# A change to a kernel

A Trainium2 kernel in raw Bass. Each change is traced through the code before it is run; then its result is given, and at the end why.

## The inputs

The reference program's inputs, by name, type and shape:

~~~text
x: float32 [16, 128, 256]
ctx_2048: float32 [16, 128, 256]
L0_attn_Wq: float32 [256, 256]
L0_attn_bq: float32 [256]
L0_attn_Wk: float32 [64, 256]
L0_attn_bk: float32 [64]
L0_attn_Wv: float32 [64, 256]
L0_attn_bv: float32 [64]
L0_attn_Wo: float32 [256, 256]
L0_attn_bo: float32 [256]
L0_attn_q_gain: float32 [16]
L0_xattn_time_decay: float32 [256]
L0_xattn_time_first: float32 [256]
L0_ffn_up_weight: float32 [1024, 256]
L0_ffn_down_weight: float32 [256, 1024]
L0_ffn_up_scale: float32 [1024]
L0_ffn_down_scale: float32 [256]
L0_ffn_output_scale: float32 [1]
~~~

## The kernel

This version passes the check below. Parts that the changes do not touch are left out, as marked.

~~~python
from contextlib import ExitStack
import numpy as np
import concourse.bass as bass
from concourse import mybir
ALU = mybir.AluOpType
ACT = mybir.ActivationFunctionType
F32 = mybir.dt.float32
F16 = mybir.dt.float16
BF16 = mybir.dt.bfloat16
I32 = mybir.dt.int32
AX_X = mybir.AxisListType.X
B, S, D = 16, 128, 256
H, KVH = 16, 4
HD = D // H
KVD = KVH * HD
NQK = H + KVH
QK = NQK * HD
DFF = 1024
T = 2
PAIRS = B // T
NC = D // 128
NJ = DFF // 128
E = D + 2 * KVD
REP = H // KVH
VW = 32
QTR = 32
BR = 96
HB = REP + 1
BLOCKS = T * HB + T
SEG = S + 1
MASKED = -1e30
RMS_EPS = 1.1920929e-07
LN_EPS = 1e-5
GAIN_LIMIT = 16.0
U_MAX = 60.0
U_MIN = -50.0
K_UP = 20.0
def build(nc, x, xT, ctxT, wqkv, biases, gains, wo, decay_in, first_in, up, down, up_s, down_s, out_s,
          rope_cos, rope_sin, ident_in, out):
    with ExitStack() as ctx:
        def sb(name, shape, dt=F32):
            return ctx.enter_context(nc.sbuf_tensor(name, shape, dt))
        def sem(name):
            return ctx.enter_context(nc.semaphore(name))
        banks = ctx.enter_context(nc.psum_tensor("banks", [128, 8, 512], F32))
        HID_N = 2
        XT_N = 4
        X_N = 3
        CTX_N = 2
        V_N = 4
        SQ_N = 1
        RSC_N = 2
        ROPE_N = 1
        ROT_N = 2
        QN_N = 2
        STACK_N = 3
        ROWS_N = 3
        PROBS_N = 3
        ATT_N = 1
        R1_N = 2
        X1_N = 2
        MV_N = 2
        KE_N = 2
        Z_N = 2
        X2_N = 3
        R3_N = 2
        OUT_N = 2
# ... lines 68 to 73 left out
        dsc_b = sb("dsc_b", [128, D])
# ... lines 75 to 89 left out
        dn_sb = sb("dn_sb", [128, NJ, D], BF16)
# ... lines 91 to 132 left out
        stats = [sb(f"stats{n}", [128, MV_N, T, 3]) for n in range(3)]
        veps = [sb(f"veps{n}", [128, MV_N, T]) for n in range(3)]
# ... lines 135 to 143 left out
        x2 = sb("x2", [128, X2_N, T, D])
# ... lines 145 to 147 left out
        hid_hi = sb("hid_hi", [128, NJ, T * S], F16)
        hid_lo = sb("hid_lo", [128, NJ, T * S], F16)
        r3 = sb("r3", [128, R3_N, T, D])
# ... lines 151 to 169 left out
            x2hi_done=1, x2lo_done=1, hid_done=8, hi0_done=1, hi1_done=1, hi2_done=1, hi3_done=1,
            lo0_done=1, lo1_done=1, lo2_done=1, lo3_done=1,
            o3_done=1, r3_done=1, ag3=1, ve3=1, rs3=1, out_done=2, of1=2, of2=2, of3=2, msq_done=1, vy3_done=1)
        ON = dict(
            qn_done="GGVVGGGV",
            hi_done="AGGGGAGA",
            lo_done="VGVVGGGG",
            stack_done="AVAAAAAA",
            kv_done="VGVVGVGG",
            newt_done="GGGVGGVG",
            guess_done="VVVGGVGV",
            lo2_done="GGGVGGVV",
            r3_done="GGVGVVVV")
        PJ = (0, 2, 4, 0, 2, 0, 6, 2)
        SC = (((2, 6), (2, 4)), ((0, 4), (2, 4)), ((6, 4), (0, 4)), ((2, 4), (6, 4)),
              ((0, 4), (0, 4)), ((4, 2), (2, 4)), ((6, 4), (6, 2)), ((2, 0), (4, 6)))
        PV = ((6, 7), (2, 3), (0, 1), (6, 7), (0, 1), (2, 3), (2, 3), (0, 1))
        AC = (6, 2, 0, 7, 0, 0, 5, 6)
        WO = (6, 2, 1, 6, 4, 4, 3, 3)
        X1 = (3, 6, 6, 6, 4, 2, 6, 5)
        YT = (0, 7, 0, 5, 3, 5, 3, 5)
        X2 = (7, 5, 6, 2, 7, 3, 7, 0)
        DN = (1, 4, 5, 6, 0, 1, 4, 6)
        UP = ((7, 6, 1, 0), (6, 5, 4, 7), (6, 2, 3, 4), (2, 4, 3, 3),
              (7, 2, 0, 1), (4, 7, 5, 6), (4, 7, 5, 6), (7, 5, 1, 7))
        IN_SBUF = ((0, 0, 1, 0), (0, 0, 1, 0), (0, 0, 1, 0), (0, 0, 1, 0),
                   (0, 0, 1, 0), (0, 0, 1, 0), (0, 0, 1, 0), (0, 0, 1, 0))
        LAST_IN_PSUM = (0, 0, 0, 0, 0, 0, 0, 1)
        WHOLE = ()
        FIRST = 2
        first_bank = banks[:, FIRST:FIRST + 2].rearrange("p b f -> p (b f)").bitcast(F16)
        sems = {n: sem(n) for n in names if n not in ON}
        sems.update({n + on: sem(n + on) for n in ON for on in sorted(set(ON[n]))})
        slots = dict(xT_in=XT_N, x_in=X_N, ctx_in=CTX_N, rows_in=ROWS_N, stored=OUT_N)
        moved = {n: [sem(f"{n}{k}") for k in range(slots[n])] for n in slots}
        project_in = [sem(f"project_in{c}") for c in range(NC)]
# ... lines 206 to 235 left out
        dn_ready = sem("dn_ready")
        def signal(name, p):
            return sems[name + ON[name][p]] if name in ON else sems[name]
        def done(eng, name, p, k=None):
            k = names[name] if k is None else k
            before = ON[name][:p].count(ON[name][p]) if name in ON else p
            eng.wait_ge(signal(name, p), before * names[name] + k)
        def turn(name, p):
            return p - 1 if name in ("rows_in", "xT_in") else p
        def arrival(name, p):
            return moved[name][turn(name, p) % slots[name]]
        def landed(eng, name, p):
            eng.wait_ge(arrival(name, p), 16 * (turn(name, p) // slots[name] + 1))
        def hidden(p, n):
            if n in WHOLE:
                return hid[:, p % HID_N]
            if IN_SBUF[p][n]:
                return hid[:, sum(IN_SBUF[q][n] for q in range(p)) % HID_N]
            return banks[:, UP[p][n]].rearrange("p (j s) -> p j s", j=2)
        def down_of(j):
            return dn_f[:, j] if j // 2 in WHOLE else dn_sb[:, j]
        def scaled(p):
            return banks[:, DN[p]].rearrange("p (t d) -> p t d", t=T) if LAST_IN_PSUM[p] else r3[:, p % R3_N]
        def alone(eng):
            eng.nop(nofuse=True)
        gain_loads = [(gain_in[:], gains.partition_broadcast(128))]
        rope_loads = [(cos_sb[:], rope_cos), (sin_sb[:], rope_sin)]
        params = [(tdec[:], decay_in), (tfirst[:], first_in), (ups_sb[:], up_s),
                  (dsc_b[:], down_s.partition_broadcast(128)), (osc_b[:], out_s.partition_broadcast(128))]
        PARAMS = 16 * len(params)
        ROPE_IN = 16 * len(rope_loads)
        GAINS = 7
        WARM = 8
        SMALL = 6
        MASKS = 8
        GUARDS = 3
        block = ctx.enter_context(nc.Block())
        @block.sync
        def _(sp):
            def load_xT(p):
                sp.dma_start(xT_sb[:, p % XT_N], xT[p]).then_inc(arrival("xT_in", p), 16)
            def load_x(p):
                sp.dma_start(x_sb[:, p % X_N], x[p]).then_inc(arrival("x_in", p), 16)
            def load_ctx(p):
                sp.dma_start(ctxT_sb[:, p % CTX_N], ctxT[p]).then_inc(arrival("ctx_in", p), 16)
            def head_rows(p):
                done(sp, "stack_done", p)
                sp.dma_start_transpose(rows[:, p % ROWS_N], stack[:, p % STACK_N].rearrange("p b g r d -> p (b g r d)"))\
                    .then_inc(arrival("rows_in", p), 16)
            def store(p):
                done(sp, "out_done", p)
                sp.dma_start(out[p], outb[:, p % OUT_N]).then_inc(arrival("stored", p), 16)
            for c in range(NC):
                sp.dma_start(xT_sb[:, 0, c], xT[0][:, c]).then_inc(first_xT_in[c], 16)
# ... lines 290 to 347 left out
        def _(pe):
# ... lines 349 to 365 left out
            def first_rows():
                done(pe, "stack_done", 0)
                pe.wait_ge(ident_half, 1)
                for b in range(BLOCKS):
                    mm = nc.tensor.transpose(first_bank[:, b * 128:(b + 1) * 128],
                                             stack[:, 0, b].rearrange("p g r d -> p (g r d)"), id_h[:])
                mm.then_inc(first_tr, 1)
            def rows_there(p):
                if p == 0:
                    pe.wait_ge(first_out, 2)
                else:
                    landed(pe, "rows_in", p)
# ... lines 378 to 422 left out
            def products(p, t):
                done(pe, "probs_done", p, 2 * (t + 1))
                if t == 0:
                    done(pe, "v_out", p)
                    if p == 0:
                        pe.wait_ge(value_ready, 1)
                for g in range(KVH):
                    r = VW * g
                    nc.tensor.matmul(banks[r:r + VW, PV[p][t], :], v_sb[:, p % V_N, t, g, :],
                                     probs[:, (T * p + t) % PROBS_N, g].rearrange("p j s -> p (j s)"),
                                     start=True, stop=True).then_inc(sems["pv_mm"], 1)
            def attention_to_tokens(p, t):
                done(pe, "un_out", p, t + 1)
                if p == 0 and t == 0:
                    pe.wait_ge(ident_done, 16)
                for j in range(REP):
                    mm = nc.tensor.transpose(banks[:, PV[p][t], j * 128:(j + 1) * 128], att_un[:, t, j, :], id_f[:])
                mm.then_inc(sems["un_tr"], 1)
            def attention_to_channels(p):
                done(pe, "att_done", p)
                a = att[:, p % ATT_N].rearrange("p t h d -> p t (h d)")
                for c in range(NC):
                    for t in range(T):
                        mm = nc.tensor.transpose(banks[:, AC[p], (2 * c + t) * 128:(2 * c + t + 1) * 128],
                                                 a[:, t, c * 128:(c + 1) * 128], id_f[:])
                mm.then_inc(sems["attT_tr"], 1)
            def project_out(p):
                done(pe, "attT_out", p)
                if p == 0:
                    pe.wait_ge(wo_in, 16)
                    pe.wait_ge(bias_out_ready, 4)
                nc.tensor.matmul(banks[:, WO[p]], ones_b[:], bias_rows[:, E:E + D].unsqueeze(1).to_broadcast([BR, T, D]),
                                 start=True, stop=False)
                for t in range(T):
                    for c in range(NC):
                        mm = nc.tensor.matmul(banks[:, WO[p], t * D:(t + 1) * D], attT_sb[:, c, t, :], wo_sb[:, c, :],
                                              start=False, stop=(t == T - 1 and c == NC - 1))
                mm.then_inc(sems["wo_mm"], 1)
            def x1_to_channels(p):
                done(pe, "x1_done", p)
                for c in range(NC):
                    for t in range(T):
                        mm = nc.tensor.transpose(banks[:, X1[p], (2 * c + t) * 128:(2 * c + t + 1) * 128],
                                                 x1[:, p % X1_N, t, c * 128:(c + 1) * 128], id_f[:])
                mm.then_inc(sems["x1T_tr"], 1)
            def mixed_to_tokens(p):
                done(pe, "ny_done", p)
                for t in range(T):
                    for c in range(NC):
                        mm = nc.tensor.transpose(banks[:, YT[p], t * D + c * 128:t * D + (c + 1) * 128], ny[:, c, t, :],
                                                 id_f[:])
                mm.then_inc(sems["ny_tr"], 1)
            def x2_to_channels(p):
                done(pe, "x2_done", p)
                for c in range(NC):
                    for t in range(T):
                        mm = nc.tensor.transpose(banks[:, X2[p], (2 * c + t) * 128:(2 * c + t + 1) * 128],
                                                 x2[:, p % X2_N, t, c * 128:(c + 1) * 128], id_f[:])
                mm.then_inc(sems["x2T_tr"], 1)
            def ffn_up(p, n):
                if n == 0:
                    done(pe, "x2hi_done", p)
                    if p == 0:
                        pe.wait_ge(up_ready, 1)
                done(pe, "x2lo_done", p)
                for s in range(2):
                    j = 2 * n + s
                    m = 0
                    for c in range(NC):
                        for part in (x2hi, x2lo):
                            mm = nc.tensor.matmul(banks[:, UP[p][n], s * T * S:(s + 1) * T * S],
                                                  up_sb[:, c, j * 128:(j + 1) * 128],
                                                  part[:, c, :, :].rearrange("p t s -> p (t s)"),
                                                  start=(m == 0), stop=(m == 2 * NC - 1))
                            m += 1
                mm.then_inc(sems["up_mm"], 1)
            def ffn_down(p, n):
                if n in WHOLE:
                    done(pe, "hid_done", p, 2 * n + 2)
                else:
                    done(pe, f"hi{n}_done", p)
                    done(pe, f"lo{n}_done", p)
                if p == 0 and n == 0:
                    pe.wait_ge(dn_ready, NJ)
                for s in range(2):
                    j = 2 * n + s
                    for t in range(T):
                        parts = [hidden(p, n)[:, s]] if n in WHOLE else [hid_hi[:, j], hid_lo[:, j]]
                        for m, part in enumerate(parts):
                            mm = nc.tensor.matmul(banks[:, DN[p], t * D:(t + 1) * D], part[:, t * S:(t + 1) * S],
                                                  down_of(j), start=(j == 0 and t == 0 and m == 0),
                                                  stop=(j == NJ - 1 and t == T - 1 and m == len(parts) - 1))
                mm.then_inc(sems["dn_mm"], 1)
            pe.wait_ge(idle_ready, 1)
            for k in range(WARM):
                nc.tensor.matmul(banks[:, PJ[0]], idle[:, 0:128], idle[:], start=True, stop=True)
            project(0)
            project(1)
            pe.wait_ge(masks_ready, MASKS)
            pe.wait_ge(guard_ready, GUARDS)
            pe.wait_ge(gain_ready, GAINS)
            plain = pe.value_load(flags[0:1, 0:1], min_val=0, max_val=1)
            def from_scores(guarded):
                project(2)
                done(pe, "rot_done", 0)
                project(3)
# ... lines 529 to 761 left out
                x2_to_channels(7)
                ffn_down(6, 0)
                ffn_down(6, 1)
                ffn_up(7, 0)
                done(pe, "hid_done", 6, 6)
                ffn_up(7, 1)
                done(pe, "o3_done", 5)
                ffn_up(7, 2)
                ffn_down(6, 2)
                ffn_down(6, 3)
                done(pe, "lo0_done", 7)
                ffn_up(7, 3)
                ffn_down(7, 0)
                ffn_down(7, 1)
                ffn_down(7, 2)
                ffn_down(7, 3)
            with pe.If(plain):
                from_scores(False)
            with pe.Else():
                from_scores(True)
        @block.scalar
        def _(act):
            for c in range(NC):
                act.dma_start(wqkv_sb[:, c], wqkv[:, c]).then_inc(project_in[c], 16)
            for dst, src in gain_loads:
                act.dma_start(dst, src).then_inc(gains_in, 16)
            act.dma_start(bias_in[:, E:E + D], biases[E:E + D].partition_broadcast(BR)).then_inc(bias_out_in, 16)
            nc.scalar.preload_act_table_set("natural_log_exp_and_others")
            def masks():
                act.wait_ge(masks_made, 2)
                for u in range(4):
                    r = QTR * u
                    nc.scalar.activation(masked[r:r + QTR], masked_f[r:r + QTR, u], ACT.Copy).then_inc(masks_ready, 1)
                    nc.scalar.activation(later[r:r + QTR], later_f[r:r + QTR, u], ACT.Copy).then_inc(masks_ready, 1)
            def decay_rates():
                act.wait_ge(params_in, PARAMS)
                nc.scalar.activation(tdec2[:], tdec[:], ACT.Exp).then_inc(rates_ready, 1)
                act.wait_ge(rates_ready, 1)
                nc.scalar.activation(tdec[:], tdec2[:], ACT.Exp, scale=-1.0).then_inc(rates_ready, 1)
            def now_gains():
                act.wait_ge(small_ready, SMALL)
                nc.scalar.activation(now_gain[:], u_clip[:], ACT.Exp).then_inc(now_ready, 1)
            def up_signs():
                act.wait_ge(up_in, 16)
                nc.scalar.activation(up_sb[:], up_f[:], ACT.Sign).then_inc(up_ready, 1)
            def down_signs():
                act.wait_ge(down_in, 16)
                nc.scalar.activation(dn_f[:], dn_f[:], ACT.Sign).then_inc(dn_signs, 1)
            def down_weights():
                act.wait_ge(dn_signs, 1)
                act.wait_ge(small_ready, SMALL)
                for j in range(NJ):
                    nc.scalar.activation(down_of(j), dn_f[:, j], ACT.Copy, scale=ups_pow[:, j:j + 1]).then_inc(dn_ready, 1)
            def squares(p):
                done(act, "qkv_mm", p)
                nc.scalar.activation(sq[:, p % SQ_N].rearrange("p (t h) d -> p t (h d)", t=T), banks[:, PJ[p]:PJ[p] + T, 0:QK],
                                     ACT.Square, scale=HD ** -0.5).then_inc(sems["sq_done"], 1)
            def take_values(p):
                done(act, "qkv_mm", p)
                nc.scalar.activation(v_sb[:, p % V_N, :, :, 0:HD],
                                     banks[:, PJ[p]:PJ[p] + T, QK:E].rearrange("p t (g d) -> p t g d", g=KVH),
                                     ACT.Copy).then_inc(sems["v_out"], 1)
            def mean_log(p):
                done(act, "ssum_done", p)
                if p == 0:
                    act.wait_ge(eps_ready, 3)
                nc.scalar.activation(lnms[:], ssum[:], ACT.Ln, bias=rms_eps[:, 0:1]).then_inc(sems["ln_rms"], 1)
            def first_root(p):
                done(act, "ln_rms", p)
                nc.scalar.activation(y0[:], lnms[:], ACT.Exp, scale=-0.5).then_inc(sems["y0_done"], 1)
            def high_heads(p):
                done(act, "qn_done", p)
                nc.scalar.activation(stack[:, p % STACK_N, 0:T * HB, :, 0, :].rearrange("p b g d -> p (b g) d"),
                                     qn[:, p % QN_N], ACT.Copy).then_inc(signal("hi_done", p), 1)
            def swap_keys(p):
                done(act, "lo_done", p)
                done(act, "hi_done", p)
                k = stack[:, p % STACK_N, 0:T * HB].rearrange("p (t b) g r d -> p t b g r d", t=T)[:, :, REP]
                for to, of in ((0, 1), (1, 0)):
                    nc.scalar.activation(stack[:, p % STACK_N, T * HB:BLOCKS, :, to, :], k[:, :, :, of, :], ACT.Copy)\
                        .then_inc(signal("stack_done", p), 1)
            def first_rows_out():
                act.wait_ge(first_tr, 1)
                half = 8
                nc.scalar.activation(rows[:, 0, 0:half].rearrange("p b s -> p (b s)"), first_bank[:, 0:half * 128], ACT.Copy)\
                    .then_inc(first_out, 1)
            def exps(p, t, h):
                done(act, "scores_mm", p, KVH * (t + 1))
                b = SC[p][t][h]
                nc.scalar.activation(probs[:, (T * p + t) % PROBS_N, 2 * h:2 * h + 2].rearrange("p n j s -> p n (j s)"),
                                     banks[:, b:b + 2], ACT.Exp).then_inc(sems["probs_done"], 1)
            def take_products(p, t):
                done(act, "pv_mm", p, KVH * (t + 1))
                nc.scalar.activation(att_un[:, t].rearrange("p j s -> p (j s)"), banks[:, PV[p][t]], ACT.Copy)\
                    .then_inc(sems["un_out"], 1)
            def take_channels(p):
                done(act, "attT_tr", p)
                nc.scalar.activation(attT_sb[:].rearrange("p c t s -> p (c t s)"), banks[:, AC[p]], ACT.Copy)\
                    .then_inc(sems["attT_out"], 1)
            def keys(p):
                done(act, "x1T_tr", p)
                if p == 0:
                    act.wait_ge(small_ready, SMALL)
                for c in range(NC):
                    nc.scalar.activation(ke[:, p % KE_N, c, 1, :, 0:S], banks[:, X1[p], c * T * S:(c + 1) * T * S]
                                         .rearrange("p (t s) -> p t s", t=T), ACT.Exp, bias=k_bias[:, c:c + 1])\
                        .then_inc(sems["ek_done"], 1)
            def log_den(p):
                done(act, "ratio_done", p)
                nc.scalar.activation(newt[:], ratio[:, :, 1], ACT.Ln).then_inc(sems["ln_done"], 1)
            def first_rec(p):
                done(act, "ln_done", p)
                nc.scalar.activation(rec0[:], newt[:], ACT.Exp, scale=-1.0).then_inc(sems["rec0_done"], 1)
            def high_x2(p):
                done(act, "x2T_tr", p)
                nc.scalar.activation(x2hi[:].rearrange("p c t s -> p (c t s)"), banks[:, X2[p]], ACT.Copy)\
                    .then_inc(sems["x2hi_done"], 1)
            def relu(p, n):
                done(act, "up_mm", p, n + 1)
                if p == 0 and n == 0:
                    act.wait_ge(small_ready, SMALL)
                for s in range(2):
                    j = 2 * n + s
                    nc.scalar.activation(hidden(p, n)[:, s], banks[:, UP[p][n], s * T * S:(s + 1) * T * S],
                                         ACT.Relu, scale=ups_man[:, j:j + 1]).then_inc(sems["hid_done"], 1)
            def high_bits(p, n):
                done(act, "hid_done", p, 2 * n + 2)
                nc.scalar.activation(hid_hi[:, 2 * n:2 * n + 2], hidden(p, n), ACT.Copy)\
                    .then_inc(signal(f"hi{n}_done", p), 1)
            def normed(n, p):
                done(act, f"rs{n + 1}", p)
                done(act, f"of{n + 1}", p)
                rows_of, to, name = ((r1[:, p % R1_N], x1[:, p % X1_N], "x1_done"), (z[:, p % Z_N], x2[:, p % X2_N], "x2_done"),
                                     (r3[:, p % R3_N], outb[:, p % OUT_N], "out_done"))[n]
                for t in range(T):
                    nc.scalar.activation(to[:, t], rows_of[:, t, :], ACT.Identity, bias=offset[n][:, p % MV_N, t:t + 1],
                                         scale=rstd[n][:, p % MV_N, t:t + 1]).then_inc(signal(name, p), 1)
# ... lines 899 to 1128 left out
            done(act, "dn_mm", 6, 1)
            high_bits(7, 0)
            relu(7, 1)
            done(act, "dn_mm", 6, 2)
            high_bits(7, 1)
            done(act, "lo2_done", 6)
            relu(7, 2)
            done(act, "dn_mm", 6, 3)
            high_bits(7, 2)
            relu(7, 3)
            done(act, "dn_mm", 6)
            high_bits(7, 3)
        @block.gpsimd
        def _(pool):
            def small_tables():
                nc.gpsimd.memset(half_neg[:], -0.5).then_inc(eps_ready, 1)
                nc.gpsimd.memset(rms_eps[:], RMS_EPS).then_inc(eps_ready, 1)
                nc.gpsimd.memset(zero[:], 0.0).then_inc(eps_ready, 1)
            def value_ones():
                nc.gpsimd.memset(v_sb[:].rearrange("p n t g d -> p (n t g) d")[:, :, HD:VW], 1.0).then_inc(value_ready, 1)
            def mask_tables():
                pool.wait_ge(eps_ready, 3)
                nc.gpsimd.affine_select(out=tables[:, 0:512], in_=zero[:].to_broadcast([128, 512]),
                                        compare_op=ALU.is_ge, fill=pool.to_reg(MASKED),
                                        base=-1, pattern=[[QTR, 4], [0, REP], [1, QTR]], channel_multiplier=-1)\
                    .then_inc(masks_made, 1)
                nc.gpsimd.affine_select(out=later_f.rearrange("p u h s -> p (u h s)"), in_=zero[:].to_broadcast([128, 16 * S]),
                                        compare_op=ALU.is_ge, fill=pool.to_reg(1.0),
                                        base=0, pattern=[[-QTR, 4], [QTR, 4], [-1, S]], channel_multiplier=1)\
                    .then_inc(masks_made, 1)
            def scan_pads():
                nc.gpsimd.memset(ke[:].rearrange("p b c a t s -> p (b c a t) s")[:, :, S:SEG], 0.0).then_inc(pads_ready, 1)
                nc.gpsimd.memset(state[:, 0:1], 0.0).then_inc(pads_ready, 1)
                nc.gpsimd.memset(shift[:], 0.0).then_inc(pads_ready, 1)
            def half_identity():
                pool.wait_ge(ident_done, 16)
                nc.gpsimd.tensor_copy(id_h[:], id_f[:]).then_inc(ident_half, 1)
            def split_out_biases():
                pool.wait_ge(bias_out_in, 16)
                rows_of, rest, to = bias_in[:, E:E + D], bias_rest[:, E:E + D], bias_rows[:, E:E + D]
                nc.gpsimd.tensor_copy(to, rows_of).then_inc(bias_out_ready, 1)
                pool.wait_ge(bias_out_ready, 1)
                nc.gpsimd.tensor_tensor(rest, rows_of, to, ALU.subtract).then_inc(bias_out_ready, 1)
                pool.wait_ge(bias_out_ready, 2)
                nc.gpsimd.tensor_copy(to[0:64], rest[0:64]).then_inc(bias_out_ready, 1)
                pool.wait_ge(bias_out_ready, 3)
                nc.gpsimd.tensor_tensor(to[0:32], rest[0:32], to[0:32], ALU.subtract).then_inc(bias_out_ready, 1)
            def guard_tables():
                pool.wait_ge(pads_ready, 3)
                pool.wait_ge(ident_done, 16)
                nc.gpsimd.affine_select(out=maskq_f.rearrange("p j s -> p (j s)"), in_=zero[:].to_broadcast([128, REP * S]),
                                        compare_op=ALU.is_ge, fill=pool.to_reg(MASKED),
                                        base=0, pattern=[[0, REP], [-1, S]], channel_multiplier=1)\
                    .then_inc(guard_ready, 1)
                nc.gpsimd.tensor_copy(id_b[:], id_f[:]).then_inc(guard_ready, 1)
                pool.wait_ge(guard_ready, 2)
                nc.gpsimd.tensor_copy(maskq_sb[:], maskq_f).then_inc(guard_ready, 1)
            def decays():
                pool.wait_ge(rates_ready, 2)
                for c in range(NC):
                    nc.gpsimd.tensor_copy(dec_sb[:, c].rearrange("p a t s -> p (a t s)"),
                                          tdec[:, c:c + 1].to_broadcast([128, 2 * T * SEG])).then_inc(decay_ready, 1)
                pool.wait_ge(decay_ready, 2)
                nc.gpsimd.memset(dec_sb[:].rearrange("p c a t s -> p (c a t) s")[:, :, S:SEG], 0.0).then_inc(decay_ready, 1)
            def inverse_root(n, p):
                done(pool, f"ag{n + 1}", p)
                if p == 0 and n == 0:
                    pool.wait_ge(eps_ready, 3)
                alone(pool)
                nc.gpsimd.tensor_scalar(veps[n][:, p % MV_N], stats[n][:, p % MV_N, :, 2], 1.0 / D, LN_EPS, ALU.mult, ALU.add)\
                    .then_inc(sems[f"ve{n + 1}"], 1)
            def root(n, p):
                done(pool, f"ve{n + 1}", p)
                nc.gpsimd.tensor_tensor(rstd[n][:, p % MV_N], veps[n][:, p % MV_N], half_neg[:], ALU.pow)\
                    .then_inc(sems[f"rs{n + 1}"], 1)
            def scale_heads(p):
                done(pool, "rscale_done", p)
                done(pool, "rot_done", p)
                nc.gpsimd.tensor_tensor(qn[:, p % QN_N], rot[:, p % ROT_N], rscale[:, p % RSC_N].unsqueeze(2)
                                        .to_broadcast([128, T * NQK, HD]), ALU.mult).then_inc(signal("qn_done", p), 1)
            def high_heads(p):
                done(pool, "qn_done", p)
                nc.gpsimd.tensor_copy(stack[:, p % STACK_N, 0:T * HB, :, 0, :].rearrange("p b g d -> p (b g) d"),
                                      qn[:, p % QN_N]).then_inc(signal("hi_done", p), 1)
            def low_heads(p):
                done(pool, "hi_done", p)
                heads = stack[:, p % STACK_N, 0:T * HB].rearrange("p b g r d -> p (b g) r d")
                nc.gpsimd.tensor_tensor(heads[:, :, 1], qn[:, p % QN_N], heads[:, :, 0], ALU.subtract)\
                    .then_inc(signal("lo_done", p), 1)
            def keys_by_context(p):
                landed(pool, "ctx_in", p)
                done(pool, "ek_done", p)
                k = ke[:, p % KE_N]
                nc.gpsimd.tensor_tensor(k[:, :, 0, :, 0:S], k[:, :, 1, :, 0:S], ctxT_sb[:, p % CTX_N], ALU.mult)\
                    .then_inc(signal("kv_done", p), 1)
            def den_by_rec(p):
                done(pool, "rec0_done", p)
                nc.gpsimd.tensor_tensor(newt[:], ratio[:, :, 1], rec0[:], ALU.mult).then_inc(signal("newt_done", p), 1)
            def num_by_rec(p):
                done(pool, "rec0_done", p)
                nc.gpsimd.tensor_tensor(ratio[:, :, 0], ratio[:, :, 0], rec0[:], ALU.mult).then_inc(signal("guess_done", p), 1)
            def low_bits(p, n):
                done(pool, f"hi{n}_done", p)
                nc.gpsimd.tensor_tensor(hid_lo[:, 2 * n:2 * n + 2], hidden(p, n),
                                        hid_hi[:, 2 * n:2 * n + 2], ALU.subtract).then_inc(signal(f"lo{n}_done", p), 1)
            def add_out(p):
                done(pool, "o3_done", p)
                nc.gpsimd.tensor_tensor(r3[:, p % R3_N], r3[:, p % R3_N], x2[:, p % X2_N], ALU.add)\
                    .then_inc(signal("r3_done", p), 1)
            nc.gpsimd.memset(idle[:], 0.0).then_inc(idle_ready, 1)
            small_tables()
# ... lines 1240 to 1316 left out
            den_by_rec(7)
            low_bits(5, 2)
            inverse_root(1, 7)
            root(1, 7)
            inverse_root(2, 3)
            root(2, 3)
            inverse_root(2, 4)
            root(2, 4)
            inverse_root(2, 5)
            root(2, 5)
            inverse_root(2, 6)
            root(2, 6)
            inverse_root(2, 7)
            root(2, 7)
        @block.vector
        def _(dve):
            nc.vector.memset(ones_b[:], 0.0).then_inc(bias_ones, 1)
            dve.wait_ge(bias_ones, 1)
            for r in (0, 32, 64):
                nc.vector.memset(ones_b[r:r + 1], 1.0).then_inc(bias_ones, 1)
            def split(a, b, landing, ready):
                dve.wait_ge(landing, 16)
                nc.vector.tensor_copy(bias_rows[:, a:b], bias_in[:, a:b]).then_inc(ready, 1)
                dve.wait_ge(ready, 1)
                nc.vector.tensor_tensor(bias_rest[:, a:b], bias_in[:, a:b], bias_rows[:, a:b], ALU.subtract).then_inc(ready, 1)
                dve.wait_ge(ready, 2)
                nc.vector.tensor_copy(bias_rows[0:64, a:b], bias_rest[0:64, a:b]).then_inc(ready, 1)
                dve.wait_ge(ready, 3)
                nc.vector.tensor_tensor(bias_rows[0:32, a:b], bias_rest[0:32, a:b], bias_rows[0:32, a:b], ALU.subtract)\
                    .then_inc(ready, 1)
            def split_biases():
                split(0, E, bias_in_done, bias_ready)
            def gains_constants():
                nc.vector.memset(gain_b[:], -0.5).then_inc(gain_ready, 1)
                dve.wait_ge(gains_in, 16)
                nc.vector.tensor_tensor(gain_sq[:], gain_in[:], gain_in[:], ALU.mult).then_inc(gain_ready, 1)
                dve.wait_ge(gain_ready, 2)
                nc.vector.tensor_reduce(gain_top[:], gain_sq[:], AX_X, ALU.max).then_inc(gain_ready, 1)
                nc.vector.tensor_scalar(gain_b[:, :, 0:H], gain_in[:].unsqueeze(1).to_broadcast([128, T, H]),
                                        -0.5 * HD ** -0.5, None, ALU.mult).then_inc(gain_ready, 1)
                dve.wait_ge(gain_ready, 4)
                nc.vector.tensor_scalar(small_f[:], gain_top[:], GAIN_LIMIT * GAIN_LIMIT, None, ALU.is_le)\
                    .then_inc(gain_ready, 1)
                dve.wait_ge(gain_ready, 5)
                nc.vector.tensor_scalar(flags[:, 0:1], small_f[:], 0.5, None, ALU.is_gt).then_inc(gain_ready, 1)
                nc.vector.tensor_scalar(flags[:, 1:2], small_f[:], 0.5, None, ALU.is_lt).then_inc(gain_ready, 1)
            def small_constants():
                dve.wait_ge(params_in, PARAMS)
                nc.vector.tensor_scalar(u_clip[:], tfirst[:], U_MAX, U_MIN, ALU.min, ALU.max).then_inc(small_ready, 1)
                nc.vector.tensor_scalar(ups_pow[:].bitcast(I32), ups_sb[:].bitcast(I32), 0x7F800000, None,
                                        ALU.bitwise_and).then_inc(small_ready, 1)
                nc.vector.tensor_scalar(ups_man[:].bitcast(I32), ups_sb[:].bitcast(I32), -0x7F800001, 0x3F800000,
                                        ALU.bitwise_and, ALU.bitwise_or).then_inc(small_ready, 1)
                nc.vector.tensor_scalar(dsc_b[:], dsc_b[:], osc_b[:, 0:1], None, ALU.mult).then_inc(small_ready, 1)
                dve.wait_ge(small_ready, 4)
                nc.vector.tensor_scalar(u_rest[:], u_clip[:], -1.0, K_UP, ALU.mult, ALU.add).then_inc(small_ready, 1)
                dve.wait_ge(small_ready, 5)
                nc.vector.tensor_scalar(k_bias[:], u_rest[:], K_UP, None, ALU.min).then_inc(small_ready, 1)
            def row_maxima(p):
                a = SC[p][0][0]
                for n in range(T * KVH):
                    done(dve, "rows_mm", p, n + 1)
                    nc.vector.tensor_reduce(row_max[:, n], banks[:, a].rearrange("p (j s) -> p j s", j=REP), AX_X,
                                            ALU.max).then_inc(sems["rows_max"], 1)
                done(dve, "max_tr", p)
                nc.vector.tensor_scalar(shift[0:T * H], banks[0:T * H, a + 1, 0:S], -1.0, None, ALU.mult)\
                    .then_inc(sems["shift_done"], 1)
            def head_sums(p):
                done(dve, "sq_done", p)
                nc.vector.tensor_reduce(ssum[:], sq[:, p % SQ_N], AX_X, ALU.add).then_inc(sems["ssum_done"], 1)
            def newton_rms(p):
                done(dve, "y0_done", p)
                if p == 0:
                    dve.wait_ge(gain_ready, GAINS)
                nc.vector.tensor_tensor(ysq[:], y0[:], y0[:], ALU.mult).then_inc(signal("ysq_done", p), 1)
                done(dve, "ysq_done", p)
                nc.vector.scalar_tensor_tensor(vy[:], ssum[:], RMS_EPS, ysq[:], ALU.add, ALU.mult)\
# ... lines 1394 to 1398 left out
                nc.vector.tensor_tensor(rscale[:, p % RSC_N], ny0[:], gain_b[:].rearrange("p t h -> p (t h)"), ALU.mult)\
                    .then_inc(signal("rscale_done", p), 1)
            def rope_sines(p):
                done(dve, "qkv_mm", p)
# ... lines 1403 to 1413 left out
            def rope_cosines(p):
                done(dve, "sin_done", p)
                q = banks[:, PJ[p]:PJ[p] + T, 0:QK].rearrange("p t (h d) -> p t h d", d=HD)
                nc.vector.tensor_tensor(q, q, cos_sb[:].unsqueeze(1).unsqueeze(1).to_broadcast([128, T, NQK, HD]), ALU.mult)\
                    .then_inc(sems["cos_done"], 1)
            def rope_sum(p):
                done(dve, "cos_done", p)
                done(dve, "sin_done", p)
                nc.vector.tensor_tensor(rot[:, p % ROT_N].rearrange("p (t h) d -> p t (h d)", t=T),
                                        banks[:, PJ[p]:PJ[p] + T, 0:QK],
                                        rope_b[:, p % ROPE_N].rearrange("p (t h) d -> p t (h d)", t=T), ALU.add)\
                    .then_inc(sems["rot_done"], 1)
            def first_rows_out():
                dve.wait_ge(first_tr, 1)
                half = 8
                nc.vector.tensor_copy(rows[:, 0, half:BLOCKS].rearrange("p b s -> p (b s)"),
                                      first_bank[:, half * 128:BLOCKS * 128]).then_inc(first_out, 1)
            def scale_heads(p):
                done(dve, "rscale_done", p)
                done(dve, "rot_done", p)
                nc.vector.tensor_tensor(qn[:, p % QN_N], rot[:, p % ROT_N], rscale[:, p % RSC_N].unsqueeze(2)
                                        .to_broadcast([128, T * NQK, HD]), ALU.mult).then_inc(signal("qn_done", p), 1)
            def low_heads(p):
                done(dve, "hi_done", p)
                heads = stack[:, p % STACK_N, 0:T * HB].rearrange("p b g r d -> p (b g) r d")
                nc.vector.tensor_tensor(heads[:, :, 1], qn[:, p % QN_N], heads[:, :, 0], ALU.subtract)\
                    .then_inc(signal("lo_done", p), 1)
            def swap_keys(p):
                done(dve, "lo_done", p)
                done(dve, "hi_done", p)
                k = stack[:, p % STACK_N, 0:T * HB].rearrange("p (t b) g r d -> p t b g r d", t=T)[:, :, REP]
                for to, of in ((0, 1), (1, 0)):
                    nc.vector.tensor_copy(stack[:, p % STACK_N, T * HB:BLOCKS, :, to, :], k[:, :, :, of, :])\
                        .then_inc(signal("stack_done", p), 1)
            def attend_norm(p):
                done(dve, "un_tr", p)
                o = banks[:, PV[p][0]:PV[p][0] + T].rearrange("p t (j g d) -> p (t j) g d", j=REP, g=KVH)
                nc.vector.reciprocal(prec[:].rearrange("p t (j g) -> p (t j) g", j=REP), o[:, :, :, HD])\
                    .then_inc(sems["prec_done"], 1)
                done(dve, "prec_done", p)
                nc.vector.tensor_tensor(att[:, p % ATT_N].rearrange("p t (j g) d -> p (t j) g d", j=REP), o[:, :, :, 0:HD],
                                        prec[:].rearrange("p t (j g) -> p (t j) g", j=REP).unsqueeze(3)
                                        .to_broadcast([128, T * REP, KVH, HD]), ALU.mult).then_inc(sems["att_done"], 1)
            def residual(p):
                done(dve, "wo_mm", p)
                landed(dve, "x_in", p)
                nc.vector.tensor_tensor(r1[:, p % R1_N].rearrange("p t d -> p (t d)"), banks[:, WO[p]],
                                        x_sb[:, p % X_N].rearrange("p t d -> p (t d)"), ALU.add).then_inc(sems["r1_done"], 1)
            def moments(n, p):
                done(dve, ("r1_done", "z_done", "r3_done")[n], p)
                rows_of = (r1[:, p % R1_N], z[:, p % Z_N], r3[:, p % R3_N])[n]
                nc.vector.bn_stats(stats[n][:, p % MV_N].rearrange("p t k -> p (t k)"), rows_of.rearrange("p t d -> p d t"))\
                    .then_inc(sems[f"ag{n + 1}"], 1)
            def offsets(n, p):
                done(dve, f"rs{n + 1}", p)
                nc.vector.scalar_tensor_tensor(offset[n][:, p % MV_N], stats[n][:, p % MV_N, :, 1], -1.0, rstd[n][:, p % MV_N],
                                               ALU.mult, ALU.mult).then_inc(signal(f"of{n + 1}", p), T)
            def normed(n, p):
                done(dve, f"rs{n + 1}", p)
                rows_of, to, name = ((r1[:, p % R1_N], x1[:, p % X1_N], "x1_done"), (z[:, p % Z_N], x2[:, p % X2_N], "x2_done"),
                                     (r3[:, p % R3_N], outb[:, p % OUT_N], "out_done"))[n]
                for t in range(T):
                    nc.vector.tensor_scalar(to[:, t], rows_of[:, t, :], stats[n][:, p % MV_N, t, 1:2], rstd[n][:, p % MV_N, t:t + 1],
                                            ALU.subtract, ALU.mult).then_inc(signal(name, p), 1)
            W = NC * T * SEG
            def scan(p):
                done(dve, "kv_done", p)
                if p == 0:
                    dve.wait_ge(decay_ready, 3)
                    dve.wait_ge(pads_ready, 3)
                nc.vector.tensor_tensor_scan(state[:, 1:2 * W + 1], dec_sb[:].rearrange("p c a t s -> p (c a t s)"),
                                             ke[:, p % KE_N].rearrange("p c a t s -> p (c a t s)"), 0.0, ALU.mult, ALU.add)\
                    .then_inc(sems["scan_done"], 1)
            def mix(p):
                done(dve, "scan_done", p)
                if p == 0:
                    dve.wait_ge(now_ready, 1)
                for c in range(NC):
                    nc.vector.scalar_tensor_tensor(
                        ratio[:, c].rearrange("p a t s -> p (a t) s"),
                        ke[:, p % KE_N, c].rearrange("p a t s -> p (a t) s")[:, :, 0:S], now_gain[:, c:c + 1],
                        state[:, 0:2 * W].rearrange("p (c n s) -> p c n s", c=NC, s=SEG)[:, c, :, 0:S],
                        ALU.mult, ALU.add).then_inc(sems["ratio_done"], 1)
            def keys_by_context(p):
                landed(dve, "ctx_in", p)
                done(dve, "ek_done", p)
                k = ke[:, p % KE_N]
                nc.vector.tensor_tensor(k[:, :, 0, :, 0:S], k[:, :, 1, :, 0:S], ctxT_sb[:, p % CTX_N], ALU.mult)\
                    .then_inc(signal("kv_done", p), 1)
            def den_by_rec(p):
                done(dve, "rec0_done", p)
                nc.vector.tensor_tensor(newt[:], ratio[:, :, 1], rec0[:], ALU.mult).then_inc(signal("newt_done", p), 1)
            def num_by_rec(p):
                done(dve, "rec0_done", p)
                nc.vector.tensor_tensor(ratio[:, :, 0], ratio[:, :, 0], rec0[:], ALU.mult).then_inc(signal("guess_done", p), 1)
            def refine(p):
                done(dve, "newt_done", p)
                done(dve, "guess_done", p)
                nc.vector.scalar_tensor_tensor(ny[:], newt[:], 2.0, ratio[:, :, 0], ALU.subtract, ALU.mult)\
                    .then_inc(sems["ny_done"], 1)
            def add_mixed(p):
                done(dve, "ny_tr", p)
                done(dve, "x1_done", p)
                nc.vector.tensor_tensor(z[:, p % Z_N].rearrange("p t d -> p (t d)"), x1[:, p % X1_N].rearrange("p t d -> p (t d)"),
                                        banks[:, YT[p]], ALU.subtract).then_inc(sems["z_done"], 1)
            def low_x2(p):
                done(dve, "x2hi_done", p)
                nc.vector.tensor_tensor(x2lo[:].rearrange("p c t s -> p (c t s)"), banks[:, X2[p]],
                                        x2hi[:].rearrange("p c t s -> p (c t s)"), ALU.subtract)\
                    .then_inc(sems["x2lo_done"], 1)
            def low_bits(p, n):
                done(dve, f"hi{n}_done", p)
                nc.vector.tensor_tensor(hid_lo[:, 2 * n:2 * n + 2], hidden(p, n),
                                        hid_hi[:, 2 * n:2 * n + 2], ALU.subtract).then_inc(signal(f"lo{n}_done", p), 1)
            def scale_out(p):
                done(dve, "dn_mm", p)
                nc.vector.tensor_tensor(scaled(p), banks[:, DN[p]].rearrange("p (t d) -> p t d", t=T),
                                        dsc_b[:].unsqueeze(1).to_broadcast([128, T, D]), ALU.mult)\
                    .then_inc(sems["o3_done"], 1)
            def add_out(p):
                done(dve, "o3_done", p)
                nc.vector.tensor_tensor(r3[:, p % R3_N], scaled(p), x2[:, p % X2_N], ALU.add)\
                    .then_inc(signal("r3_done", p), 1)
            split_biases()
            gains_constants()
            head_sums(0)
            rope_sines(0)
            rope_cosines(0)
            rope_sum(0)
            newton_rms(0)
            done(dve, "rot_done", 0)
            rope_sines(1)
            done(dve, "rscale_done", 0)
            head_sums(1)
            rope_cosines(1)
# ... lines 1549 to 1764 left out
            low_bits(6, 2)
            low_bits(6, 3)
            moments(2, 5)
            landed(dve, "stored", 2)
            normed(2, 4)
            low_bits(7, 0)
            done(dve, "out_done", 4)
            scale_out(6)
            low_bits(7, 1)
            low_bits(7, 2)
            add_out(6)
            low_bits(7, 3)
            landed(dve, "stored", 3)
            normed(2, 5)
            moments(2, 6)
            scale_out(7)
            done(dve, "out_done", 5)
            add_out(7)
            landed(dve, "stored", 4)
            normed(2, 6)
            moments(2, 7)
            landed(dve, "stored", 5)
            normed(2, 7)
def kernel(x, ctx_2048, L0_attn_Wq, L0_attn_bq, L0_attn_Wk, L0_attn_bk, L0_attn_Wv, L0_attn_bv, L0_attn_Wo,
           L0_attn_bo, L0_attn_q_gain, L0_xattn_time_decay, L0_xattn_time_first, L0_ffn_up_weight,
           L0_ffn_down_weight, L0_ffn_up_scale, L0_ffn_down_scale, L0_ffn_output_scale):
    import concourse.bacc as bacc
    from concourse.bass_utils import run_bass_kernel_spmd
    def a(v):
        return np.asarray(v)
    order = np.arange(H).reshape(KVH, REP).transpose(1, 0).reshape(H)
    wq = a(L0_attn_Wq).reshape(H, HD, D)[order].reshape(D, D)
    bq = a(L0_attn_bq).reshape(H, HD)[order].reshape(D)
    def chunked(w):
        return np.ascontiguousarray(w.reshape(-1, 128, w.shape[1]).transpose(1, 0, 2))
    def to_channels(v):
        return np.ascontiguousarray(a(v).reshape(PAIRS, T, S, NC, 128).transpose(0, 4, 3, 1, 2))
    inv_freq = (np.float32(1.0) / np.float32(10000.0) ** (np.arange(0, HD, 2, dtype=np.float32) / np.float32(HD)))
    freqs = np.outer(np.arange(S, dtype=np.float32), inv_freq.astype(np.float32)).astype(np.float32)
    cos, sin = np.cos(freqs), np.sin(freqs)
    arrays = {
        "x": np.ascontiguousarray(a(x).reshape(PAIRS, T, S, D).transpose(0, 2, 1, 3)),
        "xT": to_channels(x),
        "ctxT": to_channels(ctx_2048),
        "wqkv": chunked(np.concatenate([wq, a(L0_attn_Wk), a(L0_attn_Wv)]).T),
        "biases": np.concatenate([bq, a(L0_attn_bk), a(L0_attn_bv), a(L0_attn_bo)]),
        "gains": a(L0_attn_q_gain)[order],
        "wo": chunked(a(L0_attn_Wo).T.reshape(H, HD, D)[order].reshape(D, D)),
        "decay_in": np.ascontiguousarray(a(L0_xattn_time_decay).reshape(NC, 128).T),
        "first_in": np.ascontiguousarray(a(L0_xattn_time_first).reshape(NC, 128).T),
        "up": chunked(a(L0_ffn_up_weight).T),
        "down": chunked(a(L0_ffn_down_weight).T),
        "up_s": np.ascontiguousarray(a(L0_ffn_up_scale).reshape(NJ, 128).T),
        "down_s": a(L0_ffn_down_scale),
        "out_s": a(L0_ffn_output_scale),
        "rope_cos": np.concatenate([cos, cos], 1).astype(np.float32),
        "rope_sin": np.concatenate([sin, -sin], 1).astype(np.float32),
        "ident_in": np.eye(128, dtype=np.float32),
    }
    nc = bacc.Bacc("TRN2", target_bir_lowering=False, num_devices=1)
    args = [nc.dram_tensor(f"{n}_dram", v.shape, F32, kind="ExternalInput").ap() for n, v in arrays.items()]
    result = nc.dram_tensor("out_dram", (PAIRS, S, T, D), F32, kind="ExternalOutput").ap()
    build(nc, *args, result)
    r = run_bass_kernel_spmd(nc, [{f"{n}_dram": v for n, v in arrays.items()}], core_ids=[0])
    got = r.results[0]["out_dram"]
    return np.ascontiguousarray(got.reshape(PAIRS, S, T, D).transpose(0, 2, 1, 3)).reshape(B, S, D)
~~~

## The check

Each version is built for the chip and then run in the instruction-level simulator with its race detector on. The run must end, and the outputs must be finite and agree with the reference within bounds. A version can fail by a data race, a semaphore race, a deadlock, NaN or inf, wrong values, a read of memory that it has not written, or a refusal by the build. The simulator fills memory that was never written with NaN and refuses most reads of bytes that still belong to an earlier tile.

## Change 1, to the kernel above

~~~diff
--- before.py
+++ after.py
@@ -179,7 +179,9 @@
             newt_done="GGGVGGVG",
             guess_done="VVVGGVGV",
             lo2_done="GGGVGGVV",
-            r3_done="GGVGVVVV")
+            r3_done="GGVGVVVV",
+            out_done="VVVVVAVV",
+            of3="VVVVVAVV")
         PJ = (0, 2, 4, 0, 2, 0, 6, 2)
         SC = (((2, 6), (2, 4)), ((0, 4), (2, 4)), ((6, 4), (0, 4)), ((2, 4), (6, 4)),
               ((0, 4), (0, 4)), ((4, 2), (2, 4)), ((6, 4), (6, 2)), ((2, 0), (4, 6)))
@@ -190,6 +192,7 @@
         YT = (0, 7, 0, 5, 3, 5, 3, 5)
         X2 = (7, 5, 6, 2, 7, 3, 7, 0)
         DN = (1, 4, 5, 6, 0, 1, 4, 6)
+        LAST_DN = (6, 2)
         UP = ((7, 6, 1, 0), (6, 5, 4, 7), (6, 2, 3, 4), (2, 4, 3, 3),
               (7, 2, 0, 1), (4, 7, 5, 6), (4, 7, 5, 6), (7, 5, 1, 7))
         IN_SBUF = ((0, 0, 1, 0), (0, 0, 1, 0), (0, 0, 1, 0), (0, 0, 1, 0),
@@ -256,6 +259,8 @@
             return dn_f[:, j] if j // 2 in WHOLE else dn_sb[:, j]
         def scaled(p):
             return banks[:, DN[p]].rearrange("p (t d) -> p t d", t=T) if LAST_IN_PSUM[p] else r3[:, p % R3_N]
+        def last_down(t):
+            return banks[:, LAST_DN[t], t * D:(t + 1) * D]
         def alone(eng):
             eng.nop(nofuse=True)
         gain_loads = [(gain_in[:], gains.partition_broadcast(128))]
@@ -513,6 +518,17 @@
                                                   down_of(j), start=(j == 0 and t == 0 and m == 0),
                                                   stop=(j == NJ - 1 and t == T - 1 and m == len(parts) - 1))
                 mm.then_inc(sems["dn_mm"], 1)
+            def last_ffn_down(p, n):
+                done(pe, f"hi{n}_done", p)
+                done(pe, f"lo{n}_done", p)
+                for t in range(T):
+                    for s in range(2):
+                        j = 2 * n + s
+                        for m, part in enumerate((hid_hi[:, j], hid_lo[:, j])):
+                            mm = nc.tensor.matmul(last_down(t), part[:, t * S:(t + 1) * S], dn_sb[:, j],
+                                                  start=(j == 0 and m == 0), stop=(j == NJ - 1 and m == 1))
+                    if n == NJ // 2 - 1 or t == T - 1:
+                        mm.then_inc(sems["dn_mm"], 1)
             pe.wait_ge(idle_ready, 1)
             for k in range(WARM):
                 nc.tensor.matmul(banks[:, PJ[0]], idle[:, 0:128], idle[:], start=True, stop=True)
@@ -771,10 +787,10 @@
                 ffn_down(6, 3)
                 done(pe, "lo0_done", 7)
                 ffn_up(7, 3)
-                ffn_down(7, 0)
-                ffn_down(7, 1)
-                ffn_down(7, 2)
-                ffn_down(7, 3)
+                last_ffn_down(7, 0)
+                last_ffn_down(7, 1)
+                last_ffn_down(7, 2)
+                last_ffn_down(7, 3)
             with pe.If(plain):
                 from_scores(False)
             with pe.Else():
@@ -1138,6 +1154,8 @@
             relu(7, 3)
             done(act, "dn_mm", 6)
             high_bits(7, 3)
+            landed(act, "stored", 3)
+            normed(2, 5)
         @block.gpsimd
         def _(pool):
             def small_tables():
@@ -1326,7 +1344,6 @@
             root(2, 5)
             inverse_root(2, 6)
             root(2, 6)
-            inverse_root(2, 7)
             root(2, 7)
         @block.vector
         def _(dve):
@@ -1460,10 +1477,14 @@
                 nc.vector.tensor_tensor(r1[:, p % R1_N].rearrange("p t d -> p (t d)"), banks[:, WO[p]],
                                         x_sb[:, p % X_N].rearrange("p t d -> p (t d)"), ALU.add).then_inc(sems["r1_done"], 1)
             def moments(n, p):
-                done(dve, ("r1_done", "z_done", "r3_done")[n], p)
+                done(dve, ("r1_done", "z_done", "r3_done")[n], p, T if n == 2 and p == PAIRS - 1 else None)
                 rows_of = (r1[:, p % R1_N], z[:, p % Z_N], r3[:, p % R3_N])[n]
                 nc.vector.bn_stats(stats[n][:, p % MV_N].rearrange("p t k -> p (t k)"), rows_of.rearrange("p t d -> p d t"))\
                     .then_inc(sems[f"ag{n + 1}"], 1)
+            def variances(n, p):
+                done(dve, f"ag{n + 1}", p)
+                nc.vector.tensor_scalar(veps[n][:, p % MV_N], stats[n][:, p % MV_N, :, 2], 1.0 / D, LN_EPS, ALU.mult, ALU.add)\
+                    .then_inc(sems[f"ve{n + 1}"], 1)
             def offsets(n, p):
                 done(dve, f"rs{n + 1}", p)
                 nc.vector.scalar_tensor_tensor(offset[n][:, p % MV_N], stats[n][:, p % MV_N, :, 1], -1.0, rstd[n][:, p % MV_N],
@@ -1533,6 +1554,13 @@
             def add_out(p):
                 done(dve, "o3_done", p)
                 nc.vector.tensor_tensor(r3[:, p % R3_N], scaled(p), x2[:, p % X2_N], ALU.add)\
+                    .then_inc(signal("r3_done", p), 1)
+            def scale_half(p, t):
+                done(dve, "dn_mm", p, NJ // 2 + t)
+                nc.vector.tensor_tensor(last_down(t), last_down(t), dsc_b[:], ALU.mult).then_inc(sems["o3_done"], 1)
+            def add_half(p, t):
+                done(dve, "o3_done", p, 1 + t)
+                nc.vector.tensor_tensor(r3[:, p % R3_N, t], last_down(t), x2[:, p % X2_N, t], ALU.add)\
                     .then_inc(signal("r3_done", p), 1)
             split_biases()
             gains_constants()
@@ -1774,15 +1802,17 @@
             low_bits(7, 2)
             add_out(6)
             low_bits(7, 3)
-            landed(dve, "stored", 3)
-            normed(2, 5)
+            offsets(2, 5)
             moments(2, 6)
-            scale_out(7)
+            scale_half(7, 0)
+            scale_half(7, 1)
             done(dve, "out_done", 5)
-            add_out(7)
+            add_half(7, 0)
+            add_half(7, 1)
+            moments(2, 7)
+            variances(2, 7)
             landed(dve, "stored", 4)
             normed(2, 6)
-            moments(2, 7)
             landed(dve, "stored", 5)
             normed(2, 7)
 def kernel(x, ctx_2048, L0_attn_Wq, L0_attn_bq, L0_attn_Wk, L0_attn_bk, L0_attn_Wv, L0_attn_bv, L0_attn_Wo,
~~~

### Trace

1. The diff, hunk by hunk.
   - `ON` gains `out_done="VVVVVAVV"` and `of3="VVVVVAVV"`: each splits into V and A semaphores.
   - `LAST_DN = (6, 2)` and `last_down(t)`: bank 6 columns 0:256, bank 2 columns 256:512.
   - PE `last_ffn_down` replaces `ffn_down(7, 0..3)`; it touches `dn_mm`.
   - ACT ends with `landed(act, "stored", 3)` and `normed(2, 5)`; this reads `r3`, `rstd[2]`, `offset[2]` and writes `outb` slot 1.
   - Pool loses `inverse_root(2, 7)` and keeps `root(2, 7)`.
   - DVE: `moments` waits for T increments at the last pair; new `variances`, `scale_half`, `add_half`.
   - DVE tail: `offsets(2, 5)` replaces `normed(2, 5)`, the halves replace `scale_out(7)`/`add_out(7)`, and `moments(2, 7)` and `variances(2, 7)` precede `normed(2, 6)`.

2. Are the split counts right? For `out_done`, p=4 on V waits 4*2+2=10; p=5 on A waits 0+2=2; p=6 on V waits 5*2+2=12; p=7 waits 14. DVE normalizes 0-4, 6 and 7 by this table, giving 10, 12, 14; ACT's two activations give A=2. `store` goes through `done`, so it follows the names. For `of3`, `offsets(2, 5)` adds T=2 to `of3A`, and ACT waits 0+2. The counts agree.

3. Is bank 2 free when PE starts t=1 of pair 7? Printed users late in the tables include PJ[7]=2, SC[7][0][0]=2, PV[6][0]=2, X1[5]=2 and UP[4][1]=2. The scores read by `exps(7,0,0)` are covered because `products` waits on `probs_done`; `attend_norm(6)` is covered by `attention_to_channels` waiting `att_done`. UP[6] is (4,7,5,6) and UP[7] is (7,5,1,7), so neither uses bank 2. Bank 6 was DN[7] already; `ffn_up(6, 3)` used it, and `ffn_down(6, 3)` waits `lo3_done` before `last_ffn_down` begins. Both banks are free.

4. Accumulation groups. For t=0 the order is j=0 hi (start), j=0 lo, j=1 hi, j=1 lo, on to j=7 lo (stop), with n=0..3. For t=1 the same happens in bank 2. The Trainium skill's PSUM page says a first matmul clears bits over the whole bank of its quadrants; with one group per bank, neither start harms the other. No group is cut.

5. `dn_mm` counts. `names["dn_mm"]` is not printed, but `done(act, "dn_mm", 6, 1)` through 3 and one increment per n give 4 per pair. Pairs 0-6 reach 28. For pair 7, n=0,1,2 increment only at t=1: 29, 30, 31. At n=3, t=0 gives 32 and t=1 gives 33. `scale_half(7, 0)` waits 28+4+0=32 and `scale_half(7, 1)` waits 33. While DVE works on bank 6, PE writes bank 2, so no bank collision follows.

6. Operand legality of the halves. `scale_half` has one PSUM input and SBUF `dsc_b`, with fp32 output to PSUM. `add_half` has one PSUM input and SBUF `x2`. Both obey the rule of at most one PSUM tensor input on VectorE. Shapes are [128, 256] throughout. `o3_done` goes 8, 9 and the waits are 7+1 and 7+2. `r3_done` V has four earlier pairs (2, 4, 5, 6), so the increments give 5 and 6, and `moments(2, 7)` waits 4+2=6.

7. Does `add_half(7, t)` overwrite `r3` slot 1 while ACT still reads pair 5? `done(dve, "out_done", 5)` waits for ACT's two completions and precedes both adds. The scaling ahead of that wait writes PSUM only. ACT's `stored` wait is 16*(3//2+1)=32 on slot 1; that store finished outb slot 1's earlier contents. Closed.

8. `offset[2]` slot 1 is written by `offsets(2, 5)` as -mean*rstd after `rs3>=6`; ACT reads it after `of3A>=2`. The allocation of `offset` is left out and cannot be judged. Identity with that bias and scale computes the same normalization.

9. Slot reuse at index 1 of `stats[2]`, `veps[2]`, `rstd[2]`. `moments(2, 7)` overwrites stats after DVE saw `rs3>=6`, which follows Pool's reading for pair 5. `variances(2, 7)` overwrites veps slot 1 after the same wait, so `root(2, 5)` is done reading. Pool's `root(2, 7)` overwrites rstd slot 1 after `ve3>=8`; if that wait needs DVE's increment, it lies behind `out_done` 5, so ACT has finished. The memory slots are safe provided the `ve3` count is sound.

10. Is the `ve3` count sound with two writers? Pool's `inverse_root` does `.then_inc(sems[f"ve{n + 1}"], 1)`, and so does DVE's `variances(2, 7)`. `ve3` is not in `ON`, so it is one semaphore. After pairs 0-5 its value is 6. Pool then issues `inverse_root(2, 6)` after `ag3>=7`, and `root(2, 6)` waits `ve3>=7`. DVE adds another 1 for pair 7.

11. Does anything place Pool's pair-6 increment, or the wait for 7, before DVE's increment? After `moments(2, 6)`, DVE's waits are `dn_mm` 32 and 33 (PE, fed by pair-7 high and low parts), `o3_done` (DVE), `out_doneA` (ACT, which needs `rs3` 6, `of3A`, `stored` 3), `r3_done` (DVE), and `ag3>=8` (DVE). `rs3>=6` proves pair 5 only. Pair-7 low parts shown in DVE's tail precede `moments(2, 6)`, so PE's final counts do not lead back to Pool's work on `ag3>=7`.

12. The first DVE wait that depends on pair 6 at Pool is `rs3>=7` in `normed(2, 6)`, and that now stands after `variances(2, 7)`. In the order `landed(dve, "stored", 4)`, `normed(2, 6)`, the proof arrives too late. Hence a legal schedule has `ve3` at 6, DVE raising it to 7, and `root(2, 6)` passing while `inverse_root(2, 6)` has not written `veps[2]` slot 0. The overview page of the Trainium skill states that engines synchronize only through semaphores, so expected timing gives no order.

13. Effect on values: in the likely timing, Pool finishes its tiny pair-6 operation well before DVE passes four halves and `bn_stats`, so outputs would probably be right. `root(2, 7)` at 8 needs both increments. The fault is in what the wait for 7 proves.

14. Deadlock check. ACT's final `normed(2, 5)` needs `stored` 3, `rs3` 6 and `of3A`; DVE issues `offsets(2, 5)` before waiting on `out_doneA`. Pool's `root(2, 6)` does not need DVE beyond `ag3` 7, and `root(2, 7)` is fed by `variances` before `normed(2, 7)`. No cycle appears.

15. Weighing: banks, group flags, counts and slot reuse close. The one open fault is `ve3`, which Pool and DVE now both raise while `root(2, 6)` waits for 7 with nothing ordering the two increments. A race detector should report this although values may come out right. The forecast is a semaphore race.

Verdict before the run: it fails with a semaphore race (chance of passing: 8 in 100).

### Result

The version failed with a semaphore race.

~~~text
SemaphoreRace: DVE (I-5756) increments semaphore 160:ve3 from 7 to 8 and is not ordered after Pool (I-4946)'s wait for it >= 7, which can be met by Pool (I-4944) (incremented it to 7) and also by this update: on hardware the wait may pass after either.
~~~

## Trying a fix

Steps 10 to 12 found it: DVE I-5756 is the `variances(2, 7)` update of `ve3` from 7 to 8; Pool I-4944 and I-4946 are the pair-6 increment and wait. The repair can order DVE's update after I-4944; a wait does so without another semaphore.

~~~diff
--- before.py
+++ after.py
@@ -1483,4 +1483,5 @@
                     .then_inc(sems[f"ag{n + 1}"], 1)
             def variances(n, p):
+                done(dve, f"ve{n + 1}", p - 1)
                 done(dve, f"ag{n + 1}", p)
                 nc.vector.tensor_scalar(veps[n][:, p % MV_N], stats[n][:, p % MV_N, :, 2], 1.0 / D, LN_EPS, ALU.mult, ALU.add)\
~~~

DVE now waits for `ve3` to reach 7, which only Pool's first seven updates can supply, so its own update follows every increment that Pool's wait for 7 counts. Pool's pair-6 work needs `ag3` at 7, raised earlier by `moments(2, 6)`, so no cycle forms. No count or allocation changes. The remaining risk is a second fault hidden by this race, for example around bank 2 or `offset[2]`, whose left-out users cannot be checked. Chance of passing: 88 in 100.

The patched version passed the check.

The pass confirms that a DVE wait for `ve3` at 7 removes the report, and that the rest of change 1 passes with it; it was not run on a chip. The patch cures the fault and keeps the whole change. It gives up letting `variances(2, 7)` run ahead of Pool's pair-6 update. Another place is `ON`: splitting `ve3` by engine, with both producers using `signal`, should need no such wait.

## Why change 1 failed

An increment that a wait for a count did not count is safe when it is ordered after the wait, or after the increments that the wait counted. This is the rule behind the message. Before change 1 Pool alone raised `ve3`, in one stream with the waits of `root`, so each wait had one producer.

Chip harm is unclear: both pair-6 instructions sit in order on Pool over the same partitions, and the Trainium skill's GPSIMD page describes the stale read for partitions that a different core wrote.

The trace in hindsight. Steps 10 to 12 decided it, and they hold. Step 13's timing, that Pool is likely first, was a guess; the message's order agrees with it. Step 8 left the allocation of `offset` open, and step 3 rests on a partly omitted issue order. A first failure says nothing about what the run had not yet reached. The patched version keeps the halves, both banks and ACT's `normed(2, 5)`, and it passed, so the check bears out the bank, group, count and slot findings of steps 2 to 9 and step 14 together, though none was run alone.

To carry over. When a change moves a producer of a counting semaphore to another engine, or adds one there, check whether its increment is ordered after every earlier wait on that semaphore, or after the increments which that wait counts. If it is ordered after neither, and the wait can be met by it instead of by an increment which that wait counts, the count no longer proves which producer finished.
